# A change to a kernel

A Trainium2 kernel in raw Bass. Each change is traced through the code before it is run; then its result is given, and at the end why.

## The inputs

From the reference program:

~~~python
kernel_name = 'mk_adj_preln_d1_adj_r2_e262c9'
_drawn_inputs = setup_inputs
def setup_inputs(seed: int=0):
    np.random.seed(seed)
    _w = jnp.asarray
    def _rec_inputs():
        import jax
        import jax.numpy as jnp
        _gk = jax.random.key(seed)
        x = -0.0002422 + 1 * jax.random.normal(jax.random.fold_in(_gk, 1), (64, 128, 512), jnp.float32)
        _w = (1.0 + jnp.arange(128, dtype=jnp.float32)) ** (-0.5)
        _w = _w / _w.mean()
        _pij = jnp.clip(0.03125 * _w[:, None] * _w[None, :], 0.0, 1.0)
        _a = jax.random.uniform(jax.random.fold_in(_gk, 2), (64, 128, 128)) < _pij
        adj = _a.astype(jnp.int32)
        return (x, adj)
    x, adj = _rec_inputs()
    def _L0_gnn_setup():
        import jax, jax.numpy as jnp
        import numpy as np
        IN_DIM = 512
        OUT_DIM = 512
        BATCH = 128
        NUM_OBJS = 100
        key = jax.random.key(seed)
        k1, k2, k3, k4, k5 = jax.random.split(key, 5)
        stdv = 1.0 / np.sqrt(OUT_DIM)
        feature = jax.random.normal(k1, (BATCH, NUM_OBJS, IN_DIM), dtype=jnp.float32)
        graph = jax.random.randint(k2, (BATCH, NUM_OBJS, NUM_OBJS), 0, 2, dtype=jnp.int32)
        weight = jax.random.uniform(k3, (IN_DIM, OUT_DIM), dtype=jnp.float32, minval=-stdv, maxval=stdv)
        wq = jax.random.uniform(k4, (IN_DIM, OUT_DIM), dtype=jnp.float32, minval=-stdv, maxval=stdv)
        wk = jax.random.uniform(k5, (IN_DIM, OUT_DIM), dtype=jnp.float32, minval=-stdv, maxval=stdv)
        return {'feature': feature, 'graph': graph, 'weight': weight, 'wq': wq, 'wk': wk}
    _L0_gnn_all = _L0_gnn_setup()
    _L0_gnn_in = {k: v for k, v in _L0_gnn_all.items() if k in ('weight', 'wq', 'wk')}
    del _L0_gnn_all
    return {'x': x, 'adj': adj, 'L0_gnn_weight': _L0_gnn_in['weight'], 'L0_gnn_wq': _L0_gnn_in['wq'], 'L0_gnn_wk': _L0_gnn_in['wk']}
def setup_inputs(seed=0):
    import zlib
    import numpy as np
    out = dict(_drawn_inputs(seed))
    spreads = {}
    factors = {}
    for name, (base, spread) in spreads.items():
        noise = np.random.default_rng([zlib.crc32(name.encode()), seed]).standard_normal(out[name].shape)
        drawn = base * np.exp(spread * noise) if base else spread * noise
        out[name] = jnp.asarray(drawn.astype(out[name].dtype))
    for name, factor in factors.items():
        out[name] = (out[name] * factor).astype(out[name].dtype)
    return out
~~~

## The kernel

This version passes the check below. Parts that the changes do not touch are left out, as marked.

~~~python
import concourse.bass as bass
from concourse import mybir
from contextlib import ExitStack
def graph_attention_kernel(nc, x, adj, weight, wq, wk, out):
    F32, F16, BF16, I32 = mybir.dt.float32, mybir.dt.float16, mybir.dt.bfloat16, mybir.dt.int32
    ALU = mybir.AluOpType
    ACT = mybir.ActivationFunctionType
    AX = mybir.AxisListType
    B, N, D = x.shape
    K = D // N
    GB = 4
    G = B // GB
    HG, HD, HK = GB // 2, D // 2, K // 2
    UNROLL = 4
    LAST = G - 1
    FIRST = 2
    LOOPED = FIRST + 1
# ... lines 18 to 23 stand in the diff
    T_SCALE = 2.0 ** 15 / (H_SCALE * D * W_TOP)
    P_SCALE = 2.0 ** 14
    EXP_MASK = 0x7F800000
    INV_BITS = float(0x7F000000)
    assert N == 128 and D == 512 and B % GB == 0 and TURNS > 1 and len(REST) >= 2 and LAST % 2
    def later(g):
        return not (isinstance(g, int) and g == 0)
    S1, S2, S3, S4 = range(4)
    T1, T2, T3, T4 = range(4)
    N_P1, N_P5, N_P2, N_P6, N_P7, N_P3, N_P4 = range(1, 8)
    OPERANDS = {N_P1: ((0, 0), (0, 0)), N_P2: ((0, 1), (1, 0)), N_P3: (S4, (1, 1)), N_P4: ((1, 1), T4),
                N_P5: (S1, T1), N_P6: (S2, T2), N_P7: (S3, T3)}
    def made(g, n):
        return 7 * g + (n - 7 * FIRST)
    def made_v(g, n):
        if isinstance(g, int) and g == LAST and n in (N_P2, N_P6):
# ... lines 40 to 47 left out
    x_dram = x.rearrange("b n d -> n b d")
    adj_dram = adj.rearrange("b n m -> n b m")
    out_dram = out.rearrange("b n d -> n b d")
    ctx = ExitStack()
    with ctx:
# ... lines 53 to 56 left out
        def sem(name):
            return ctx.enter_context(nc.semaphore(name))
        x_sb = sb("x_sb", [N, UNROLL, GB, D], F32)
# ... lines 60 to 70 left out
        v_hi = sb("v_hi", [N, GB, D], F16)
        v_lo = sb("v_lo", [N, GB, D], F16)
        spare = sb("spare", [N, 4, HG, HD], F32)
        p5_t, p5_v, c22_t, c22_v = (spare[:, k].rearrange("p a b -> p (a b)") for k in range(4))
        w_sb = sb("w_sb", [N, K, D], F32)
# ... lines 76 to 90 left out
        ident = sb("ident", [N, N], F32)
# ... lines 92 to 94 left out
        w_max = sb("w_max", [N, 3, K], F32)
# ... lines 96 to 102 left out
        out_unscale = sb("out_unscale", [N, 1], F32)
        raw_stats = sb("raw_stats", [N, GB, 6], F32)
        mean_var = sb("mean_var", [N, GB, 2], F32)
        eps = sb("eps", [N, GB], F32)
        minus_one = sb("minus_one", [N, GB], F32)
        minus_half = sb("minus_half", [N, GB], F32)
        h_scale = sb("h_scale", [N, GB], F32)
        inv_std = sb("inv_std", [N, GB], F32)
        var_eps = sb("var_eps", [N, GB], F32)
        neg_mean = sb("neg_mean", [N, GB], F32)
        rstd = sb("rstd", [N, GB], F32)
        shift = sb("shift", [N, GB], F32)
# ... lines 115 to 121 left out
        p_hi = sb("p_hi", [N, GB, N], F16)
        p_lo = sb("p_lo", [N, GB, N], F16)
        bank = [pb(f"bank{k}", [N, D], F32) for k in range(7)]
        s_bank = pb("s_bank", [N, GB, N], F32)
        s_flat = s_bank[:].rearrange("p b n -> p (b n)")
        TA, TB, TE, VA, VB, VE, FREE = range(7)
        M_BANK = [bank[k][:] for k in range(K)]
        def v_bank(g):
            return M_BANK if g == 1 else [bank[VB][:], bank[VE][:], bank[FREE][:], bank[TA][:]]
        def out_bank(g):
            if isinstance(g, int) and g == 0:
                return [bank[VB][:], bank[VE][:], bank[FREE][:], s_flat]
# ... lines 134 to 145 stand in the diff
        consts_made = sem("consts_made")
        ident_made = sem("ident_made")
        top_step = sem("top_step")
        top_filled = sem("top_filled")
        w_maxed = sem("w_maxed")
# ... lines 151 to 155 left out
        wt_split = sem("wt_split")
# ... lines 157 to 166 left out
        mt_split = sem("mt_split")
# ... lines 168 to 171 left out
        t_copied = sem("t_copied")
# ... lines 173 to 176 left out
        v_hi_made = sem("v_hi_made")
        t_split = sem("t_split")
        v_split = sem("v_split")
        out_filled = sem("out_filled")
        out_read = sem("out_read")
        stats_taken = sem("stats_taken")
        meanvar_made = sem("meanvar_made")
        ln_step = sem("ln_step")
        rstd_made = sem("rstd_made")
        h_made = sem("h_made")
# ... lines 187 to 205 left out
        def turn(i, j):
            return i * (UNROLL // 2) + (j + 1) // 2
# ... lines 208 to 211 left out
        def _(sp):
            def load_x(g):
                sp.dma_start(x_sb[:, g % UNROLL], x_dram[:, g * GB:(g + 1) * GB, :]).then_inc(x_loaded[g % UNROLL], 16)
            def load_adj(g):
                sp.dma_start(adj_sb[:, g % 2], adj_dram[:, g * GB:(g + 1) * GB, :]).then_inc(adj_loaded[g % 2], 16)
            def transpose_mask(g):
                s = g % 2
                sp.wait_ge(mask_made, g + 1)
                if g >= 2:
                    sp.wait_ge(scores_read, g - 1)
                sp.dma_start_transpose(maskT[:, s], mask[:, s].rearrange("p b m -> p (b m)")).then_inc(maskT_landed[s], 16)
            def transpose_first(b, n, landed):
                sp.wait_ge(h_hi_made, b + n)
                sp.dma_start_transpose(hT_hi[:, 0, b:b + n].rearrange("p b k n -> p (b k) n"),
                                       hn_hi[:, 0, b:b + n].rearrange("p b d -> p (b d)")).then_inc(landed, 16)
                sp.wait_ge(h_split, b + n)
# ... lines 228 to 232 left out
            def transpose_h(g):
                if g >= 2:
                    sp.wait_ge(scores_filled, g - 1)
                sp.wait_ge(h_hi_made, GB * (g + 1))
                transpose_part(hT_hi, hn_hi, g % 2, 0, hT_landed)
                sp.wait_ge(h_split, GB * (g + 1))
                transpose_part(hT_lo, hn_lo, g % 2, 0, hT_landed)
            def transpose_sums(g):
                sp.wait_ge(s_hi_made, sums(g, 4))
                transpose_part(hT_hi, hn_hi, g % 2, GB, sT_landed)
                sp.wait_ge(s_split, sums(g, 4))
                transpose_part(hT_lo, hn_lo, g % 2, GB, sT_landed)
            def store(g):
                for b in range(GB):
                    sp.wait_ge(out_read, GB * g + b + 1)
                    sp.dma_start(out_dram[:, g * GB + b:g * GB + b + 1, :],
                                 x_sb[:, g % UNROLL, b:b + 1]).then_inc(stored[g % UNROLL], 16)
            def period(g):
# ... lines 251 to 253 left out
                store(g - 1)
                if g + 3 < G:
                    sp.wait_ge(stored[(g - 1) % UNROLL], 16 * GB * ((g - 1) // UNROLL + 1))
                    load_x(g + 3)
                if g + 1 < G:
                    transpose_mask(g + 1)
                if g + 3 < G:
                    load_adj(g + 3)
            for r in (0, 2):
# ... lines 263 to 270 stand in the diff
            load_x(2)
            transpose_first(0, 1, hT0_landed[0])
            transpose_first(1, 1, hT0_landed[1])
# ... lines 274 to 277 left out
            transpose_mask(1)
            load_adj(3)
            sp.wait_ge(mt_summed, 4)
# ... lines 281 to 289 stand in the diff
            nc.gpsimd.memset(eps[:], EPS).then_inc(consts_made, 1)
            nc.gpsimd.memset(minus_one[:], -1.0).then_inc(consts_made, 1)
            nc.gpsimd.memset(minus_half[:], -0.5).then_inc(consts_made, 1)
            nc.gpsimd.memset(h_scale[:], H_SCALE).then_inc(consts_made, 1)
            nc.gpsimd.memset(ones[:], 1.0).then_inc(consts_made, 1)
# ... lines 295 to 311 stand in the diff
                nc.gpsimd.tensor_tensor(hn_lo[:, s, b], h[:, b], hn_hi[:, s, b], ALU.subtract).then_inc(h_split, 1)
            def quadrant(p, q):
                return h[:, HG * p:HG * (p + 1), HD * q:HD * (q + 1)]
            def sum_s1(g):
                pool.wait_ge(h_made, GB * g + GB)
                nc.gpsimd.tensor_tensor(s32[:, S1], quadrant(1, 0), quadrant(1, 1), ALU.add).then_inc(s_made, 1)
# ... lines 318 to 325 left out
            def lo_of_sum(g, s, n, f):
                pool.wait_ge(s_hi_made, sums(g, n + 1))
                low = hn_lo[:, s, GB + f].rearrange("p (b d) -> p b d", b=HG)
                high = hn_hi[:, s, GB + f].rearrange("p (b d) -> p b d", b=HG)
# ... lines 330 to 342 left out
            def period(g, j):
                layernorm_scales(g + 2)
# ... lines 345 to 351 stand in the diff
            nc.gpsimd.tensor_tensor(wt32[:, T1], w_sb[:, 0:HK, HD:], w_sb[:, 0:HK, :HD], ALU.subtract).then_inc(wt_summed, 1)
            nc.gpsimd.tensor_tensor(wt32[:, T3], w_sb[:, HK:, HD:], w_sb[:, 0:HK, HD:], ALU.subtract).then_inc(wt_summed, 1)
            layernorm_scales(1)
            pool.wait_ge(wt_summed, 1)
            nc.gpsimd.tensor_tensor(wt32[:, T2], w_sb[:, HK:, HD:], wt32[:, T1], ALU.subtract).then_inc(wt_summed, 1)
            pool.wait_ge(wt_summed, 3)
            nc.gpsimd.tensor_tensor(wt32[:, T4], w_sb[:, HK:, :HD], wt32[:, T2], ALU.subtract).then_inc(wt_summed, 1)
# ... lines 359 to 361 left out
            nc.gpsimd.tensor_tensor(mt32[:, T1], m32[:, 0:HK, HD:], m32[:, 0:HK, :HD], ALU.subtract).then_inc(mt_summed, 1)
            nc.gpsimd.tensor_tensor(mt32[:, T3], m32[:, HK:, HD:], m32[:, 0:HK, HD:], ALU.subtract).then_inc(mt_summed, 1)
            pool.wait_ge(mt_summed, 1)
            nc.gpsimd.tensor_tensor(mt32[:, T2], m32[:, HK:, HD:], mt32[:, T1], ALU.subtract).then_inc(mt_summed, 1)
            layernorm_scales(2)
            pool.wait_ge(mt_summed, 3)
            nc.gpsimd.tensor_tensor(mt32[:, T4], m32[:, HK:, :HD], mt32[:, T2], ALU.subtract).then_inc(mt_summed, 1)
# ... lines 369 to 377 left out
            layernorm_scales(3)
            sums_of_h(3, 1)
            lows_of_sums(3, 1)
            period(FIRST, FIRST)
            with pool.Fori(0, TURNS) as i:
                for j in range(LOOPED, LOOPED + UNROLL):
                    period(i * UNROLL + j, j)
# ... lines 385 to 388 left out
        def _(act):
            for r in (1, 3):
                act.dma_start(wk_sb[:, r], wk[r * N:(r + 1) * N, :]).then_inc(wk_loaded[r], 16)
# ... lines 392 to 398 stand in the diff
                else:
                    act.wait_ge(s_made, sums(g, 0))
                nc.scalar.activation(h[:, b], x_sb[:, s, b], ACT.Relu, bias=shift[:, b:b + 1],
                                     scale=rstd[:, b:b + 1]).then_inc(h_made, 1)
            def hi_of_h(g, s, b, turns=0, sum_turns=0):
                act.wait_ge(h_made, GB * g + b + 1)
                if b == 0 and not (isinstance(turns, int) and turns == 0):
                    act.wait_ge(hT_landed[s], 2 * 16 * turns)
                if b == 0 and not (isinstance(sum_turns, int) and sum_turns == 0):
                    act.wait_ge(sT_landed[s], 2 * 16 * sum_turns)
                nc.scalar.activation(hn_hi[:, s, b], h[:, b], ACT.Copy).then_inc(h_hi_made, 1)
            def hi_of_sum(g, s, n, f):
                act.wait_ge(s_made, sums(g, n + 1))
                nc.scalar.activation(hn_hi[:, s, GB + f].rearrange("p (b d) -> p b d", b=HG), s32[:, f],
                                     ACT.Copy).then_inc(s_hi_made, 1)
            def t_quadrant(p, q):
                return tT_hi[:, HK * q:HK * (q + 1), HG * p:HG * (p + 1), :]
            def v_quadrant(p, q):
                return v_hi[:, HG * p:HG * (p + 1), HD * q:HD * (q + 1)]
            def t_view(src):
                return src.rearrange("p (c b n) -> p c b n", c=HK, b=HG)
            def v_view(src):
                return src.rearrange("p (b d) -> p b d", b=HG)
# ... lines 422 to 427 stand in the diff
                nc.scalar.activation(p5_t, bank[TE][:], ACT.Copy).then_inc(t_copied, 1)
            def copy_p1_v(g):
                act.wait_ge(v_filled, made_v(g, N_P1))
                act.wait_ge(v_split, 4 * g)
# ... lines 432 to 435 left out
            def hi_of_t11(g):
                act.wait_ge(scores_filled, g)
                act.wait_ge(t_filled, made(g, N_P2))
                nc.scalar.activation(t_quadrant(0, 0), t_view(bank[TA][:]), ACT.Copy, scale=T_SCALE).then_inc(t_hi, 1)
# ... lines 440 to 442 left out
            def hi_of_t12(g):
                act.wait_ge(t_filled, made(g, N_P3))
                nc.scalar.activation(t_quadrant(0, 1), t_view(bank[TE][:]), ACT.Copy, scale=T_SCALE).then_inc(t_hi, 1)
            def hi_of_t21(g):
                act.wait_ge(t_filled, made(g, N_P4))
                nc.scalar.activation(t_quadrant(1, 0), t_view(bank[TB][:]), ACT.Copy, scale=T_SCALE).then_inc(t_hi, 1)
            def hi_of_v11(g):
                act.wait_ge(out_filled, GB * g)
# ... lines 451 to 461 left out
            def exponentials(g):
                act.wait_ge(shift_made, g + 1)
                if later(g):
                    act.wait_ge(p_split, GB * g)
                    act.wait_ge(sum_scaled, g)
                for b in range(GB):
                    nc.scalar.activation(exps[:, b], alpha[:, b], ACT.Exp, bias=shift_max[:, b:b + 1], scale=s_unscale[:],
                                         accum_out=row_sum[:, b:b + 1]).then_inc(exp_made, 1)
            def hi_of_whole_v(g, b):
                act.wait_ge(whole_v, whole(g, b + 1))
                if later(g):
                    act.wait_ge(out_filled, GB * g)
                nc.scalar.activation(v_hi[:, b], v_bank(g)[b], ACT.Copy, scale=T_SCALE).then_inc(v_hi_made, 1)
# ... lines 475 to 480 left out
            def hi_of_p(g):
                act.wait_ge(inv_made, g + 1)
                if later(g):
                    act.wait_ge(out_filled, GB * g)
                for b in range(GB):
                    nc.scalar.activation(p_hi[:, b], exps[:, b], ACT.Copy, scale=row_inv[:, b:b + 1]).then_inc(p_hi_made, 1)
# ... lines 487 to 537 left out
            for k in range(K):
                nc.scalar.activation(w_hi[:, k], w_sb[:, k], ACT.Copy, scale=w_scale[:]).then_inc(w_hi_made, 1)
# ... lines 540 to 553 left out
            hi_of_whole_v(0, 1)
            hi_of_whole_t(0, 1)
            hi_of_whole_v(0, 2)
# ... lines 557 to 565 left out
            hi_of_whole_v(0, 3)
            act.wait_ge(hT0_landed[0], 2 * 16)
            hi_of_h(2, 0, 0)
            act.wait_ge(hT0_landed[1], 2 * 16)
# ... lines 570 to 579 stand in the diff
            for f in range(4):
                nc.scalar.activation(mt_hi[:, f], mt32[:, f], ACT.Copy).then_inc(mt_hi_made, 1)
            hi_of_whole_t(1, 1)
            hi_of_sum(2, 0, 0, S1)
            hi_of_sum(2, 0, 1, S3)
            hi_of_whole_t(1, 2)
            hi_of_whole_t(1, 3)
            hi_of_sum(2, 0, 2, S2)
# ... lines 588 to 605 stand in the diff
            with act.Fori(0, TURNS) as i:
                for j in range(LOOPED, LOOPED + UNROLL):
                    period(i + j // UNROLL, j % UNROLL)
            for g in REST:
                period(g // UNROLL, g % UNROLL, nxt2=g + 2 < G)
            copy_p1_t(LAST)
            exponentials(LAST - 1)
# ... lines 613 to 620 left out
            exponentials(LAST)
# ... lines 622 to 624 left out
            hi_of_v22(LAST)
            hi_of_v21(LAST)
        @block.vector
# ... lines 628 to 636 stand in the diff
            def t_quadrant(dst, p, q):
                return dst[:, HK * q:HK * (q + 1), HG * p:HG * (p + 1), :]
            def v_quadrant(dst, p, q):
                return dst[:, HG * p:HG * (p + 1), HD * q:HD * (q + 1)]
            def lo_of_t(g, n, src, p, q):
                vec.wait_ge(t_hi, 4 * g + n + 1)
                nc.vector.scalar_tensor_tensor(t_quadrant(tT_lo, p, q), src.rearrange("p (c b n) -> p c b n", c=HK, b=HG),
                                               T_SCALE, t_quadrant(tT_hi, p, q), ALU.mult, ALU.subtract).then_inc(t_split, 1)
            def lo_of_v(g, n, src, p, q):
                vec.wait_ge(v_hi_made, 4 * g + n + 1)
                nc.vector.scalar_tensor_tensor(v_quadrant(v_lo, p, q), src.rearrange("p (b d) -> p b d", b=HG),
                                               T_SCALE, v_quadrant(v_hi, p, q), ALU.mult, ALU.subtract).then_inc(v_split, 1)
            def sum_x_t(g):
                vec.wait_ge(t_filled, made(g, N_P6))
                vec.wait_ge(t_copied, done(g, 2))
                nc.vector.tensor_tensor(bank[TE][:], bank[TB][:], p5_t, ALU.add).then_inc(t_summed, 1)
            def sum_c22_t(g):
                vec.wait_ge(t_filled, made(g, N_P7))
                nc.vector.tensor_tensor(c22_t, bank[TB][:], p5_t, ALU.add).then_inc(t_summed, 1)
            def sum_x_v(g):
                vec.wait_ge(v_filled, made_v(g, N_P6))
                vec.wait_ge(v_copied, done(g, 2))
                nc.vector.tensor_tensor(bank[VE][:], bank[VB][:], p5_v, ALU.add).then_inc(v_summed, 1)
            def sum_c22_v(g):
                vec.wait_ge(v_filled, made_v(g, N_P7))
                nc.vector.tensor_tensor(c22_v, bank[VB][:], p5_v, ALU.add).then_inc(v_summed, 1)
            def make_mask(g, s, loads):
                vec.wait_ge(adj_loaded[s], 16 * loads)
                if not isinstance(g, int) or g > 1:
                    vec.wait_ge(maskT_landed[s], 16 * (loads - 1))
                nc.vector.tensor_scalar(mask[:, s], adj_sb[:, s], 0.0, None, ALU.not_equal).then_inc(mask_made, 1)
            def softmax_shift(g, s, loads):
                vec.wait_ge(scores_filled, g + 1)
                vec.wait_ge(maskT_landed[s], 16 * loads)
                if later(g):
                    vec.wait_ge(exp_made, GB * g)
                nc.vector.scalar_tensor_tensor(alpha[:], s_bank[:], 0.0, maskT[:, s], ALU.max,
                                               ALU.mult).then_inc(scores_read, 1)
# ... lines 675 to 677 left out
                nc.vector.tensor_scalar(shift_max[:], row_max[:], s_unscale[:], -1.0, ALU.mult,
                                        ALU.mult).then_inc(shift_made, 1)
            def softmax_sum(g):
                vec.wait_ge(exp_made, GB * g + GB)
                nc.vector.tensor_scalar(row_sum_s[:], row_sum[:], 1.0 / P_SCALE, None,
                                        ALU.mult).then_inc(sum_scaled, 1)
                vec.wait_ge(sum_scaled, g + 1)
# ... lines 685 to 692 stand in the diff
            def residual(g, s, b):
                vec.wait_ge(out_filled, GB * g + b + 1)
                nc.vector.scalar_tensor_tensor(x_sb[:, s, b], out_bank(g)[b], out_unscale[:], x_sb[:, s, b],
                                               ALU.mult, ALU.add).then_inc(out_read, 1)
            def period(i, j, nxt=True, nxt2=True):
                g = i * UNROLL + j
                def stats2(b):
                    stats(g + 2, (j + 2) % UNROLL, i + (j + 2) // UNROLL + 1, b)
                softmax_shift(g - 1, (j + 1) % 2, i * (UNROLL // 2) + (j + 1) // 2)
# ... lines 702 to 705 left out
                if nxt2:
                    stats2(2)
                    stats2(3)
                    vec.wait_ge(stats_taken, GB * (g + 2) + GB)
# ... lines 710 to 718 left out
                for b in range(GB):
                    residual(g - 1, (j - 1) % UNROLL, b)
# ... lines 721 to 724 left out
                lo_of_t(g, 2, bank[TE][:], 0, 1)
                lo_of_t(g, 3, bank[TB][:], 1, 0)
# ... lines 727 to 729 left out
            def lo_of_whole_v(g, b):
                vec.wait_ge(v_hi_made, GB * g + b + 1)
                nc.vector.scalar_tensor_tensor(v_lo[:, b], v_bank(g)[b], T_SCALE, v_hi[:, b], ALU.mult,
                                               ALU.subtract).then_inc(v_split, 1)
            def lo_of_whole_t(g, c):
# ... lines 735 to 740 stand in the diff
                mean_variance(g, b)
            def lo_of_wt(f):
                vec.wait_ge(wt_hi_made, f + 1)
                nc.vector.scalar_tensor_tensor(wt_lo[:, f], wt32[:, f], w_scale[:], wt_hi[:, f], ALU.mult,
                                               ALU.subtract).then_inc(wt_split, 1)
            def lo_of_mt(f):
                vec.wait_ge(mt_hi_made, f + 1)
                nc.vector.tensor_tensor(mt_lo[:, f], mt32[:, f], mt_hi[:, f], ALU.subtract).then_inc(mt_split, 1)
            def weight_max(w, dst):
                nc.vector.tensor_reduce(dst, w, AX.X, ALU.max, apply_absolute_value=True).then_inc(w_maxed, 1)
            for r in range(K):
                vec.wait_ge(wk_loaded[r], 16)
                weight_max(wk_sb[:, r], w_max[:, 2, r:r + 1])
            for r in range(K):
# ... lines 755 to 771 stand in the diff
            nc.vector.tensor_scalar(w_top2[:], w_top[:], 2.0 ** -60, 2.0 ** 60, ALU.max,
                                    ALU.min).then_inc(scale_step, 1)
            vec.wait_ge(scale_step, 2)
# ... lines 775 to 777 left out
            nc.vector.tensor_scalar(ipow2[:].bitcast(I32), pow2[:].bitcast(I32), -1.0, INV_BITS, ALU.mult,
                                    ALU.add).then_inc(scale_step, 1)
            vec.wait_ge(scale_step, 4)
            w_factor, m_factor = W_TOP / 2, W_TOP / (4 * D)
            nc.vector.tensor_scalar(w_scale[:], ipow2[:, 0:1], w_factor, None, ALU.mult).then_inc(scale_step, 1)
            vec.wait_ge(scale_step, 5)
            for k in range(K):
                vec.wait_ge(w_hi_made, k + 1)
                nc.vector.scalar_tensor_tensor(w_lo[:, k], w_sb[:, k], w_scale[:], w_hi[:, k], ALU.mult,
                                               ALU.subtract).then_inc(w_split, 1)
            nc.vector.scalar_tensor_tensor(m_scale[:], ipow2[:, 1:2], m_factor, ipow2[:, 2:3], ALU.mult,
                                           ALU.mult).then_inc(scale_step, 1)
            nc.vector.tensor_scalar(out_unscale[:], pow2[:, 0:1], 1.0 / (P_SCALE * H_SCALE * T_SCALE * w_factor), None,
# ... lines 791 to 798 stand in the diff
                nc.vector.scalar_tensor_tensor(m_lo[:, k], M_BANK[k], m_scale[:], m_hi[:, k], ALU.mult,
                                               ALU.subtract).then_inc(m_split, 1)
            make_mask(0, 0, 1)
            make_mask(1, 1, 1)
            for b in range(GB):
                stats_all(2, 2, b)
            lo_of_whole_t(0, 0)
            lo_of_whole_v(0, 0)
            lo_of_whole_v(0, 1)
            lo_of_whole_t(0, 1)
            lo_of_whole_v(0, 2)
            lo_of_wt(0)
            lo_of_wt(1)
            lo_of_whole_t(0, 2)
            lo_of_whole_t(0, 3)
            lo_of_whole_v(0, 3)
            vec.wait_ge(scale_step, SCALE_STEPS)
            softmax_shift(0, 0, 1)
            lo_of_wt(2)
# ... lines 818 to 839 stand in the diff
                    period(i + j // UNROLL, j % UNROLL)
            for g in REST:
                period(g // UNROLL, g % UNROLL, nxt=g + 1 < G, nxt2=g + 2 < G)
            softmax_shift(LAST - 1, (LAST - 1) % 2, (LAST - 1) // 2 + 1)
            softmax_sum(LAST - 1)
            lo_of_p(LAST - 1)
            sum_x_t(LAST)
            lo_of_t(LAST, 0, bank[TA][:], 0, 0)
            sum_c22_t(LAST)
            lo_of_t(LAST, 1, c22_t, 1, 1)
            lo_of_t(LAST, 2, bank[TE][:], 0, 1)
            for b in range(HG):
                residual(LAST - 1, (LAST - 1) % UNROLL, b)
            lo_of_t(LAST, 3, bank[TB][:], 1, 0)
            for b in range(HG, GB):
                residual(LAST - 1, (LAST - 1) % UNROLL, b)
            softmax_shift(LAST, LAST % 2, LAST // 2 + 1)
            sum_x_v(LAST)
# ... lines 858 to 869 stand in the diff
                if isinstance(a, tuple):
                    return part[:, s, HG * a[0]:HG * (a[0] + 1), HK * a[1]:HK * (a[1] + 1)]
                return part[:, s, GB + a].rearrange("p (b k) n -> p b k n", b=HG)
            def right(part, sums, b):
                if isinstance(b, tuple):
                    return part[:, HK * b[0]:HK * (b[0] + 1), HD * b[1]:HD * (b[1] + 1)]
                return sums[:, b]
            def product_t(s, n, dst, first):
# ... lines 878 to 880 left out
                for c in range(HK):
                    o = dst[:, c * HD:(c + 1) * HD].rearrange("p (b n) -> p b n", b=HG)
                    cols = slice(c * N, (c + 1) * N)
                    for k in range(HK):
                        nc.tensor.matmul(o, bh[:, k, cols], ah[:, :, k], start=first and c == 0 and k == 0, stop=False,
# ... lines 886 to 913 left out
            def product_out(g, b):
                dst = out_bank(g)[b]
                nc.tensor.matmul(dst, p_hi[:, b], v_hi[:, b], start=True, stop=False)
                nc.tensor.matmul(dst, p_hi[:, b], v_lo[:, b], start=False, stop=False)
                nc.tensor.matmul(dst, p_lo[:, b], v_hi[:, b], start=False, stop=True).then_inc(out_filled, 1)
            def outs(g):
                pe.wait_ge(p_split, GB * g + GB)
                product_out(g, 0)
                pe.wait_ge(scores_read, g + 1)
                product_out(g, 1)
                pe.wait_ge(t_split, 4 * g + 5)
# ... lines 925 to 956 stand in the diff
            def transpose_wk(r):
                pe.wait_ge(wk_loaded[r], 16)
                if r >= 2:
                    pe.wait_ge(wkT_copied, r - 1)
                for k in range(K):
                    last = nc.tensor.transpose(wT_bank[r % 2][:, k], wk_sb[:, r, k * N:(k + 1) * N], ident[:])
                last.then_inc(wkT_filled, 1)
            def transpose_wq(r):
# ... lines 965 to 969 left out
                for k in range(K):
                    last = nc.tensor.transpose(wT_bank[r % 2][:, k], wq_sb[:, r, k * N:(k + 1) * N], ident[:])
                last.then_inc(wqT_filled, 1)
            def product_m(c, ks=range(K)):
                pe.wait_ge(wkT_copied, K)
                pe.wait_ge(wqT_copied, c + 1)
                for k in ks:
                    last = nc.tensor.matmul(M_BANK[c], wqT[:, k, c], wkT[:, k], start=k == 0,
                                            stop=k == K - 1)
                if k == K - 1:
                    last.then_inc(m_filled, 1)
            def whole_product_v(g, b):
                s, dst = g % 2, v_bank(g)[b]
                for k in range(K):
                    if g == 0 and b == 0:
                        pe.wait_ge(w_split, k + 1)
                    nc.tensor.matmul(dst, hT_hi[:, s, b, k], w_hi[:, k], start=k == 0, stop=False)
                    nc.tensor.matmul(dst, hT_hi[:, s, b, k], w_lo[:, k], start=False, stop=False)
                    last = nc.tensor.matmul(dst, hT_lo[:, s, b, k], w_hi[:, k], start=False, stop=k == K - 1)
                last.then_inc(whole_v, 1)
            def whole_product_t(g, c):
                s, cols = g % 2, slice(c * N, (c + 1) * N)
                for k in range(K):
                    nc.tensor.matmul(M_BANK[c], m_hi[:, k, cols], hT_hi[:, s, 0:GB, k], start=k == 0, stop=False)
                    nc.tensor.matmul(M_BANK[c], m_hi[:, k, cols], hT_lo[:, s, 0:GB, k], start=False, stop=False)
                    last = nc.tensor.matmul(M_BANK[c], m_lo[:, k, cols], hT_hi[:, s, 0:GB, k], start=False,
# ... lines 996 to 1009 stand in the diff
            pe.wait_ge(top_step, 3)
            pe.wait_ge(consts_made, 5)
            nc.tensor.matmul(top_bank[:, N:N + 3], ones[:], top_diag[:], start=True, stop=True).then_inc(top_filled, 1)
            product_m(2, range(2, K))
            product_m(3)
# ... lines 1015 to 1024 left out
            pe.wait_ge(v_split, GB)
# ... lines 1026 to 1030 left out
            for b in range(GB):
                product_out(0, b)
            for b in range(GB):
                pe.wait_ge(t_split, K + b + 1)
# ... lines 1035 to 1043 stand in the diff
            pe.wait_ge(hT_landed[s], 2 * 16 * turns)
            product_t(s, N_P1, bank[TA][:], True)
            pe.wait_ge(sT_landed[s], 2 * 16 * sum_turns)
            product_t(s, N_P5, bank[TE][:], True)
            pe.wait_ge(v_split, GB * LAST)
            product_v(s, N_P1, bank[VA][:], True)
            pe.wait_ge(t_copied, done(LAST, 1))
            product_t(s, N_P2, bank[TA][:], False)
            product_t(s, N_P6, bank[TB][:], False)
            product_v(s, N_P5, bank[VE][:], True)
            pe.wait_ge(t_summed, done(LAST, 1))
            product_t(s, N_P7, bank[TB][:], False)
            product_t(s, N_P3, bank[TE][:], False)
            pe.wait_ge(t_summed, done(LAST, 2))
            product_t(s, N_P4, bank[TB][:], False)
            outs(LAST - 1)
            pe.wait_ge(out_read, GB * LAST - 2)
# ... lines 1061 to 1067 left out
            pe.wait_ge(v_summed, done(LAST, 2))
            product_v(s, N_P4, bank[VB][:], False)
            pe.wait_ge(out_read, GB * LAST)
# ... lines 1071 to 1077 stand in the diff
    import concourse.bacc as _bacc
    from concourse import mybir as _mybir
    from concourse.bass_utils import run_bass_kernel_spmd as _run
# ... lines 1081 to 1091 left out
~~~

## The check

Each version is built for the chip and then run in the instruction-level simulator with its race detector on. The run must end, and the outputs must be finite and agree with the reference within bounds. A version can fail by a data race, a semaphore race, a deadlock, NaN or inf, wrong values, a read of memory that it has not written, or a refusal by the build. The simulator fills memory that was never written with NaN and refuses most reads of bytes that still belong to an earlier tile.

## Change 1, to the kernel above

~~~diff
--- before.py
+++ after.py
@@ -18,6 +18,7 @@
     TURNS = (LAST - 2 - LOOPED) // UNROLL
     REST = range(LOOPED + TURNS * UNROLL, LAST)
     SCALE_STEPS = 8
+    WARM = 12
     EPS = 1e-5
     H_SCALE = 2.0 ** 10
     W_TOP = 2.0 ** 13
@@ -134,12 +135,14 @@
             if isinstance(g, int) and g == LAST:
                 return [bank[TB][:], bank[TE][:], bank[TA][:], bank[FREE][:]]
             return [bank[FREE][:], s_flat, bank[TA][:], bank[FREE][:]]
+        last_half = [bank[FREE][:, :HD], s_flat[:, :HD]]
         wT_bank = [bank[VB][:].rearrange("p (k n) -> p k n", k=K), bank[VE][:].rearrange("p (k n) -> p k n", k=K)]
         top_bank = bank[FREE]
+        x0_loaded = [sem(f"x0_loaded{k}") for k in range(2)]
         x_loaded = [sem(f"x_loaded{s}") for s in range(UNROLL)]
         adj_loaded = [sem(f"adj_loaded{s}") for s in range(2)]
         stored = [sem(f"stored{s}") for s in range(UNROLL)]
-        w_loaded = sem("w_loaded")
+        w_loaded = [sem(f"w_loaded{k}") for k in range(2)]
         wq_loaded = [sem(f"wq_loaded{r}") for r in range(K)]
         wk_loaded = [sem(f"wk_loaded{r}") for r in range(K)]
         ident_zeroed = sem("ident_zeroed")
@@ -263,8 +266,10 @@
                 sp.dma_start(wk_sb[:, r], wk[r * N:(r + 1) * N, :]).then_inc(wk_loaded[r], 16)
             for r in (0, 2):
                 sp.dma_start(wq_sb[:, r], wq[r * N:(r + 1) * N, :]).then_inc(wq_loaded[r], 16)
-            load_x(0)
-            sp.dma_start(w_sb[:], weight.rearrange("(k p) d -> p k d", p=N)).then_inc(w_loaded, 16)
+            for b in (0, HG):
+                sp.dma_start(x_sb[:, 0, b:b + HG], x_dram[:, b:b + HG, :]).then_inc(x0_loaded[b // HG], 16)
+            for k in (0, HK):
+                sp.dma_start(w_sb[:, k:k + HK], weight.rearrange("(k p) d -> p k d", p=N)[:, k:k + HK]).then_inc(w_loaded[k // HK], 16)
             load_adj(0)
             load_x(1)
             load_adj(1)
@@ -281,9 +286,16 @@
             load_x(3)
             for g in range(1, G):
                 period(g)
-            store(LAST)
+            for b in range(GB - 1):
+                sp.wait_ge(out_read, GB * LAST + b + 1)
+                sp.dma_start(out_dram[:, GB * LAST + b:GB * LAST + b + 1, :],
+                             x_sb[:, LAST % UNROLL, b:b + 1]).then_inc(stored[LAST % UNROLL], 16)
+            for f in range(2):
+                sp.wait_ge(out_read, B + f)
+                sp.dma_start(out_dram[:, B - 1, HD * f:HD * (f + 1)],
+                             x_sb[:, LAST % UNROLL, GB - 1, HD * f:HD * (f + 1)]).then_inc(stored[LAST % UNROLL], 16)
             for s in range(UNROLL):
-                sp.wait_ge(stored[s], 16 * B // UNROLL)
+                sp.wait_ge(stored[s], 16 * (B // UNROLL + (s == LAST % UNROLL)))
         @block.gpsimd
         def _(pool):
             nc.gpsimd.memset(ident[:], 0.0).then_inc(ident_zeroed, 1)
@@ -295,17 +307,27 @@
             pool.wait_ge(ident_zeroed, 1)
             nc.gpsimd.affine_select(out=ident[:], in_=ident[:], compare_op=ALU.not_equal, fill=1.0, base=0,
                                     pattern=[[-1, N]], channel_multiplier=1).then_inc(ident_made, 1)
+            def first_scales(f):
+                c = slice(HG * f, HG * (f + 1))
+                pool.wait_ge(meanvar_made, HG * (f + 1))
+                nc.gpsimd.tensor_tensor(var_eps[:, c], mean_var[:, c, 1], eps[:, c], ALU.add).then_inc(ln_step, 1)
+                nc.gpsimd.tensor_tensor(neg_mean[:, c], mean_var[:, c, 0], minus_one[:, c], ALU.mult).then_inc(ln_step, 1)
+                pool.wait_ge(ln_step, 4 * f + 2)
+                nc.gpsimd.tensor_tensor(inv_std[:, c], var_eps[:, c], minus_half[:, c], ALU.pow).then_inc(ln_step, 1)
+                pool.wait_ge(ln_step, 4 * f + 3)
+                nc.gpsimd.tensor_tensor(rstd[:, c], inv_std[:, c], h_scale[:, c], ALU.mult).then_inc(ln_step, 1)
+                pool.wait_ge(ln_step, 4 * f + 4)
+                nc.gpsimd.tensor_tensor(shift[:, c], neg_mean[:, c], rstd[:, c], ALU.mult).then_inc(rstd_made, 1)
             def layernorm_scales(g):
                 pool.wait_ge(meanvar_made, GB * g + GB)
-                if later(g):
-                    pool.wait_ge(h_made, GB * g)
+                pool.wait_ge(h_made, GB * g)
                 nc.gpsimd.tensor_tensor(var_eps[:], mean_var[:, :, 1], eps[:], ALU.add).then_inc(ln_step, 1)
                 nc.gpsimd.tensor_tensor(neg_mean[:], mean_var[:, :, 0], minus_one[:], ALU.mult).then_inc(ln_step, 1)
-                pool.wait_ge(ln_step, 4 * g + 2)
+                pool.wait_ge(ln_step, 4 * g + 6)
                 nc.gpsimd.tensor_tensor(inv_std[:], var_eps[:], minus_half[:], ALU.pow).then_inc(ln_step, 1)
-                pool.wait_ge(ln_step, 4 * g + 3)
+                pool.wait_ge(ln_step, 4 * g + 7)
                 nc.gpsimd.tensor_tensor(rstd[:], inv_std[:], h_scale[:], ALU.mult).then_inc(ln_step, 1)
-                pool.wait_ge(ln_step, 4 * g + 4)
+                pool.wait_ge(ln_step, 4 * g + 8)
                 nc.gpsimd.tensor_tensor(shift[:], neg_mean[:], rstd[:], ALU.mult).then_inc(rstd_made, 1)
             def lo_of_h(g, s, b):
                 pool.wait_ge(h_hi_made, GB * g + b + 1)
@@ -345,7 +367,8 @@
                 sums_of_h(g + 2, j % 2)
                 lows_of_sums(g + 2, j % 2)
             pool.wait_ge(consts_made, 5)
-            layernorm_scales(0)
+            first_scales(0)
+            first_scales(1)
             for b in range(GB):
                 lo_of_h(0, 0, b)
             pool.wait_ge(w_split, K)
@@ -392,7 +415,7 @@
             for r in (1, 3):
                 act.dma_start(wq_sb[:, r], wq[r * N:(r + 1) * N, :]).then_inc(wq_loaded[r], 16)
             def normalise_h(g, s, b):
-                act.wait_ge(rstd_made, g + 1)
+                act.wait_ge(rstd_made, 1 if isinstance(g, int) and g == 0 and b < HG else g + 2)
                 if isinstance(g, int) and g <= FIRST:
                     if g > 0:
                         act.wait_ge(h_split, GB * (g - 1) + b + 1)
@@ -422,6 +445,8 @@
             def copy_p1_t(g):
                 act.wait_ge(t_filled, made(g, N_P1))
                 act.wait_ge(t_split, 4 * g)
+                if isinstance(g, int) and g == FIRST:
+                    act.wait_ge(v_split, GB + TB + 1)
                 nc.scalar.activation(bank[TB][:], bank[TA][:], ACT.Copy).then_inc(t_copied, 1)
             def copy_p5_t(g):
                 act.wait_ge(t_filled, made(g, N_P5))
@@ -570,10 +595,10 @@
             hi_of_h(2, 0, 1)
             normalise_h(2, 2, 2)
             normalise_h(2, 2, 3)
-            exponentials(0)
             act.wait_ge(hT0_landed[2], 2 * 16)
             hi_of_h(2, 0, 2)
             hi_of_h(2, 0, 3)
+            exponentials(0)
             hi_of_p(0)
             hi_of_whole_t(1, 0)
             act.wait_ge(mt_summed, 4)
@@ -588,18 +613,18 @@
             hi_of_sum(2, 0, 3, S4)
             hi_of_whole_v(1, 0)
             normalise_h(3, 3, 0)
+            hi_of_h(3, 1, 0, turn(0, 1))
             normalise_h(3, 3, 1)
             hi_of_whole_v(1, 1)
-            hi_of_h(3, 1, 0, turn(0, 1))
             hi_of_h(3, 1, 1)
             normalise_h(3, 3, 2)
             hi_of_whole_v(1, 2)
             hi_of_h(3, 1, 2)
             normalise_h(3, 3, 3)
             hi_of_h(3, 1, 3)
+            hi_of_whole_v(1, 3)
             hi_of_sum(3, 1, 0, S1)
             hi_of_sum(3, 1, 1, S3)
-            hi_of_whole_v(1, 3)
             hi_of_sum(3, 1, 2, S2)
             hi_of_sum(3, 1, 3, S4)
             period(0, FIRST)
@@ -628,9 +653,9 @@
         def _(vec):
             def stats(g, s, loads, b):
                 if b == 0:
-                    vec.wait_ge(x_loaded[s], 16 * loads)
+                    vec.wait_ge(x_loaded[s], 16 * (loads - (s == 0)))
                     if later(g):
-                        vec.wait_ge(rstd_made, g)
+                        vec.wait_ge(rstd_made, g + 1)
                 nc.vector.bn_stats(raw_stats[:, b], x_sb[:, s, b]).then_inc(stats_taken, 1)
             def mean_variance(g, b):
                 nc.vector.bn_aggr(mean_var[:, b], raw_stats[:, b]).then_inc(meanvar_made, 1)
@@ -685,8 +710,8 @@
                 if later(g):
                     vec.wait_ge(p_hi_made, GB * g)
                 nc.vector.reciprocal(row_inv[:], row_sum_s[:]).then_inc(inv_made, 1)
-            def lo_of_p(g):
-                for b in range(GB):
+            def lo_of_p(g, graphs=range(GB)):
+                for b in graphs:
                     vec.wait_ge(p_hi_made, GB * g + b + 1)
                     nc.vector.scalar_tensor_tensor(p_lo[:, b], exps[:, b], row_inv[:, b:b + 1], p_hi[:, b], ALU.mult,
                                                    ALU.subtract).then_inc(p_split, 1)
@@ -735,6 +760,12 @@
                 vec.wait_ge(t_hi, K * g + c + 1)
                 nc.vector.scalar_tensor_tensor(tT_lo[:, c], M_BANK[c].rearrange("p (b n) -> p b n", b=GB), T_SCALE,
                                                tT_hi[:, c], ALU.mult, ALU.subtract).then_inc(t_split, 1)
+            def stats_first(b):
+                if b % HG == 0:
+                    vec.wait_ge(x0_loaded[b // HG], 16)
+                nc.vector.bn_stats(raw_stats[:, b], x_sb[:, 0, b]).then_inc(stats_taken, 1)
+                vec.wait_ge(stats_taken, b + 1)
+                mean_variance(0, b)
             def stats_all(g, s, b):
                 stats(g, s, 1, b)
                 vec.wait_ge(stats_taken, GB * g + b + 1)
@@ -755,17 +786,17 @@
                 vec.wait_ge(wq_loaded[r], 16)
                 weight_max(wq_sb[:, r], w_max[:, 1, r:r + 1])
             for b in range(GB):
-                stats_all(0, 0, b)
-            vec.wait_ge(w_loaded, 16)
-            weight_max(w_sb[:], w_max[:, 0])
-            vec.wait_ge(w_maxed, 2 * K + 1)
+                stats_first(b)
+            for k in range(2):
+                vec.wait_ge(w_loaded[k], 16)
+                weight_max(w_sb[:, HK * k:HK * (k + 1)], w_max[:, 0, HK * k:HK * (k + 1)])
+            vec.wait_ge(w_maxed, 2 * K + 2)
             nc.vector.tensor_reduce(w_top[:], w_max[:], AX.X, ALU.max).then_inc(top_step, 1)
             vec.wait_ge(top_filled, 1)
             nc.vector.tensor_reduce(top_col[:], top_bank[0:3, 0:N], AX.X, ALU.max).then_inc(top_step, 1)
             vec.wait_ge(top_step, 2)
             nc.vector.tensor_scalar(top_diag[:], ident[0:3, 0:3], top_col[:], None, ALU.mult).then_inc(top_step, 1)
             stats_all(1, 1, 0)
-            stats_all(1, 1, 1)
             vec.wait_ge(top_filled, 2)
             nc.vector.tensor_copy(w_top[:], top_bank[:, N:N + 3]).then_inc(scale_step, 1)
             vec.wait_ge(scale_step, 1)
@@ -791,8 +822,8 @@
                                     ALU.mult).then_inc(scale_step, 1)
             nc.vector.scalar_tensor_tensor(s_unscale[:], pow2[:, 1:2], 1.0 / (H_SCALE ** 2 * T_SCALE * m_factor),
                                            pow2[:, 2:3], ALU.mult, ALU.mult).then_inc(scale_step, 1)
-            stats_all(1, 1, 2)
-            stats_all(1, 1, 3)
+            for b in range(1, GB):
+                stats_all(1, 1, b)
             vec.wait_ge(scale_step, 6)
             for k in range(K):
                 vec.wait_ge(m_hi_made, k + 1)
@@ -818,22 +849,25 @@
             softmax_sum(0)
             lo_of_p(0)
             lo_of_whole_t(1, 0)
-            lo_of_wt(3)
-            for b in range(GB):
-                stats_all(3, 3, b)
             lo_of_whole_t(1, 1)
+            stats_all(3, 3, 0)
+            stats_all(3, 3, 1)
             lo_of_whole_t(1, 2)
+            stats_all(3, 3, 2)
+            stats_all(3, 3, 3)
             lo_of_whole_t(1, 3)
             for b in range(GB):
                 residual(0, 0, b)
+            make_mask(2, 0, 2)
             lo_of_mt(0)
+            lo_of_whole_v(1, 0)
             lo_of_mt(1)
-            lo_of_whole_v(1, 0)
+            lo_of_whole_v(1, 1)
+            lo_of_wt(3)
+            lo_of_whole_v(1, 2)
             lo_of_mt(2)
+            lo_of_whole_v(1, 3)
             lo_of_mt(3)
-            make_mask(2, 0, 2)
-            for b in range(1, GB):
-                lo_of_whole_v(1, b)
             period(0, FIRST)
             with vec.Fori(0, TURNS) as i:
                 for j in range(LOOPED, LOOPED + UNROLL):
@@ -858,12 +892,18 @@
             softmax_sum(LAST)
             sum_c22_v(LAST)
             lo_of_v(LAST, 0, bank[VA][:], 0, 0)
-            lo_of_p(LAST)
+            lo_of_p(LAST, range(HG))
             lo_of_v(LAST, 1, bank[VE][:], 0, 1)
+            lo_of_p(LAST, range(HG, GB))
             lo_of_v(LAST, 2, c22_v, 1, 1)
             lo_of_v(LAST, 3, bank[VB][:], 1, 0)
-            for b in range(GB):
+            for b in range(GB - 1):
                 residual(LAST, LAST % UNROLL, b)
+            for f in range(2):
+                vec.wait_ge(out_filled, B + f)
+                o = x_sb[:, LAST % UNROLL, GB - 1, HD * f:HD * (f + 1)]
+                nc.vector.scalar_tensor_tensor(o, last_half[f], out_unscale[:], o,
+                                               ALU.mult, ALU.add).then_inc(out_read, 1)
         @block.tensor
         def _(pe):
             def left(part, s, a):
@@ -925,32 +965,47 @@
                 product_out(g, 2)
                 pe.wait_ge(out_read, GB * g + 1)
                 product_out(g, 3)
+            def first_use(g, split, f):
+                if g == FIRST:
+                    pe.wait_ge(split, f + 1)
             def period(i, j):
                 g = i * UNROLL + j
                 s = j % 2
                 pe.wait_ge(hT_landed[s], 2 * 16 * turn(i, j))
+                if g == FIRST:
+                    pe.wait_ge(v_split, GB + TA + 1)
                 product_t(s, N_P1, bank[TA][:], True)
                 pe.wait_ge(sT_landed[s], 2 * 16 * sum_turn(i, j))
+                if g == FIRST:
+                    pe.wait_ge(v_split, GB + TE + 1)
+                first_use(g, mt_split, T1)
                 product_t(s, N_P5, bank[TE][:], True)
                 pe.wait_ge(v_split, 4 * g)
                 product_v(s, N_P1, bank[VA][:], True)
+                first_use(g, wt_split, T1)
                 product_v(s, N_P5, bank[VE][:], True)
                 pe.wait_ge(t_copied, done(g, 1))
                 product_t(s, N_P2, bank[TA][:], False)
+                first_use(g, mt_split, T2)
                 product_t(s, N_P6, bank[TB][:], False)
                 pe.wait_ge(v_copied, done(g, 1))
                 product_v(s, N_P2, bank[VA][:], False)
+                first_use(g, wt_split, T2)
                 product_v(s, N_P6, bank[VB][:], False)
                 outs(g - 1)
                 pe.wait_ge(t_summed, done(g, 1))
+                first_use(g, mt_split, T3)
                 product_t(s, N_P7, bank[TB][:], False)
                 pe.wait_ge(v_summed, done(g, 1))
+                first_use(g, wt_split, T3)
                 product_v(s, N_P7, bank[VB][:], False)
                 product_t(s, N_P3, bank[TE][:], False)
                 pe.wait_ge(t_summed, done(g, 2))
+                first_use(g, mt_split, T4)
                 product_t(s, N_P4, bank[TB][:], False)
                 product_v(s, N_P3, bank[VE][:], False)
                 pe.wait_ge(v_summed, done(g, 2))
+                first_use(g, wt_split, T4)
                 product_v(s, N_P4, bank[VB][:], False)
                 pe.wait_ge(out_read, GB * g - 2)
                 scores(g, s)
@@ -996,14 +1051,18 @@
                                             stop=k == K - 1)
                 last.then_inc(whole_t, 1)
             pe.wait_ge(ident_made, 1)
+            for k in range(WARM):
+                nc.tensor.transpose(top_bank[:, N * (k % K):N * (k % K + 1)], ident[:], ident[:])
             for r in range(K):
                 transpose_wk(r)
             transpose_wq(0)
+            product_m(0, range(2))
             transpose_wq(1)
-            product_m(0)
+            product_m(0, range(2, K))
             transpose_wq(2)
+            product_m(1, range(2))
             transpose_wq(3)
-            product_m(1)
+            product_m(1, range(2, K))
             pe.wait_ge(top_step, 1)
             nc.tensor.transpose(top_bank[0:3, 0:N], w_top[:], ident[:]).then_inc(top_filled, 1)
             product_m(2, range(2))
@@ -1035,9 +1094,6 @@
                 whole_product_v(1, b)
             pe.wait_ge(out_read, GB)
             scores(1, 1, quadrants=False)
-            pe.wait_ge(v_split, GB + TE + 1)
-            pe.wait_ge(mt_split, 4)
-            pe.wait_ge(wt_split, 4)
             for g in range(FIRST, LAST):
                 period(g // UNROLL, g % UNROLL)
             s, turns, sum_turns = LAST % 2, turn(LAST // UNROLL, LAST % UNROLL), sum_turn(LAST // UNROLL, LAST % UNROLL)
@@ -1071,7 +1127,13 @@
             for b in range(GB):
                 pe.wait_ge(p_split, GB * LAST + b + 1)
                 pe.wait_ge(v_split, GB * LAST + (2 if b < HG else 4))
-                product_out(LAST, b)
+                if b < GB - 1:
+                    product_out(LAST, b)
+            for f in range(2):
+                dst, cols = last_half[f], slice(HD * f, HD * (f + 1))
+                nc.tensor.matmul(dst, p_hi[:, b], v_hi[:, b, cols], start=True, stop=False)
+                nc.tensor.matmul(dst, p_hi[:, b], v_lo[:, b, cols], start=False, stop=False)
+                nc.tensor.matmul(dst, p_lo[:, b], v_hi[:, b, cols], start=False, stop=True).then_inc(out_filled, 1)
 _INS = ["x", "adj", "L0_gnn_weight", "L0_gnn_wq", "L0_gnn_wk"]
 def kernel(**inputs):
     import numpy as _np
~~~

### Trace

1. Inventory, in diff order.
 - `WARM = 12`; `last_half` on bank FREE and `s_flat`, 256 columns each; semaphores `x0_loaded[2]` and `w_loaded[2]`.
 - SP: the x(0) and weight loads are cut in two; the last graph is stored in halves; the final `stored` count changes.
 - Pool: `first_scales(f)`; `ln_step` offsets of `layernorm_scales` change.
 - ACT: `normalise_h` threshold, extra `v_split` wait in `copy_p1_t`, reordered `exponentials(0)`, `hi_of_h(3,1,0)`, `hi_of_whole_v(1,3)`.
 - Vector: `x_loaded` and `rstd_made` thresholds, partial `lo_of_p`, `stats_first`, two weight maxima, reordered prologue, last residual in halves.
 - PE: `first_use`, per-bank `v_split` waits, warm-up transposes, `product_m` halves, three waits removed, last output in halves.

2. Layer-norm counts. `first_scales(0)` waits `meanvar_made` 2, adds two to `ln_step`, waits 2, 3, 4, then makes `rstd_made` 1. `first_scales(1)` waits `meanvar_made` 4, then `ln_step` 6, 7, 8, and makes `rstd_made` 2. `layernorm_scales(1)` starts at 8; its waits are 4+6=10, 11, 12. For g=2 they are 14, 15, 16, and for g=15, 66, 67, 68. After group g `rstd_made` is g+2. `normalise_h` waits 1 for graphs 0 and 1, 2 for graphs 2 and 3, and g+2 later. The counts agree.

3. Can group 1 overwrite statistics still in use? `stats(1)` waits `rstd_made` 2, reached after both halves have read `mean_var`. `layernorm_scales(1)` waits `h_made` 4, so ACT has finished with `rstd` and `shift`. Every layer-norm step on Pool that reads an earlier step's result has an `ln_step` wait, which the Trainium skill's GPSIMD page requires across cores.

4. x loads. Group 0 now increments `x0_loaded`, so `x_loaded[0]` first rises for group 4. There j=2, i=0 gives loads 2, and `16 * (loads - (s == 0))` is 16. Group 12 has loads 4 and waits 48; groups 4, 8, 12 supply 48. Slots 1 to 3 subtract zero. Vector waits on each half at b=0 and b=2. ACT follows `rstd_made`, behind those waits, and `residual(0)` runs on Vector later.

5. Weights. Each half has its own 16. The reduction reads [128,2,512] and writes [128,2]. `w_maxed` is 4+4+2=10, equal to `2 * K + 2`. The `w_max` layout is unchanged. Its consumers follow Vector's reduction or `w_split`.

6. Warm-up. Twelve fp32 transposes write 128-column pieces of FREE after `ident_made`. Nothing else uses FREE until PE's own `w_top` transpose, which increments `top_filled`. The Trainium skill's tensor page states that matmuls start and complete in program order, so the later write wins. The bank is 512 columns wide; the largest end is 512.

7. `product_m(0, range(2))` stands before `transpose_wq(1)`. Does it wait on something behind it? It needs `wkT_copied` 4 and `wqT_copied` 1, both from transposes already issued. `product_m(1, range(2))` needs 2, with wq 0, 1, 2 issued. The interposed transposes write VB or VE, while the groups are open in TA and TB, so no `start` clears their bits. The copying code is left out; nothing printed makes a first copy depend on a second transpose.

8. Removed waits: `v_split` GB+TE+1=7, `mt_split` 4, `wt_split` 4. PE's period takes Python integers, so `g == FIRST` holds at the first call. At g=2, P1 writes TA after `v_split` 5, the end of Vector's read of `M_BANK[0]`. P5 writes TE after 7. VA is written after 8. VB and VE held outputs of group 0, and PE waited `out_read` 4 before `scores(1)`.

9. Bank TB: P6 goes to TB, but ACT writes it earlier in `copy_p1_t`. The old 7 at PE covered that. P1 now guarantees only 5, so graph 1 of `lo_of_whole_v(1, 1)` could still be reading TB. ACT's new `v_split` GB+TB+1=6 covers exactly that reader. P6 with `start` false finds bits set by the whole-product matmuls in all 512 columns, as it must to accumulate.

10. Low halves of the summed weights. `OPERANDS` gives P5 T1, P6 T2, P7 T3, P4 T4; P1, P2, P3 take quadrants on the right. `first_use` waits 1, 2, 3, 4 stand before those products for both t and v. Vector issues `lo_of_mt` 0,1,2,3 and `lo_of_wt` 0,1,2,3 in that order, and each waits for its high half. The definitions of `wt32` and `mt32` are left out, so overlap with `spare` cannot be examined; none is printed.

11. Prologue cycles. Vector's `stats_all(3, 3, 0)` waits `rstd_made` 4, from `layernorm_scales(2)`, needing `meanvar_made` 12 and `h_made` 8, both earlier. `lo_of_whole_t(1, 1)` needs ACT after `mt_summed` 4, which Pool makes after those same scales. `make_mask(2,0,2)` needs adj 2 and `maskT_landed[0]` 16; SP gets them from mask 0, though that load line is left out. ACT's `hi_of_h(3,1,0)` waits `hT_landed[1]` 32, group 1's transposes, needed already by `whole_product_v(1)`. `exponentials(0)` now follows `hT0_landed[2]`, which depends on group 0's transposes and not on the softmax. Delaying `hi_of_sum(3)` past `hi_of_whole_v(1,3)` only delays Pool; that V needs PE and `lo_of_whole_t(1,3)`, neither needing group 3 sums. No cycle forms.

12. Tail on ACT/Vector: `lo_of_p(LAST)` gives `p_split` 62, then 64 after `lo_of_v` 1. PE's waits for b=0,1 are 61, 62 and `v_split` 62; for b=2,3 they are 63, 64 and 64. All are reached.

13. Last output. The loop leaves b=3. Three `product_out` calls bring `out_filled` to 63; halves bring 64 and 65, matching Vector's `B + f`. `out_read` likewise gives 64, 65 for SP. FREE's old contents were read by `out_read` 60, waited by PE. The scores in `s_bank` were read in `softmax_shift(LAST)`, which precedes `p_split`. While Vector reads FREE, PE writes `s_bank`, another bank. Slot 3 receives 16 plus 1 stores: 272, equal to the final wait; others 256. DRAM halves are disjoint.

14. Weighing. The riskiest new access is ACT's copy into TB at g=2, closed by `act.wait_ge(v_split, GB + TB + 1)`. The PE reads of the low sums are closed by `first_use`. What remains is unseen aliasing or an unseen user of a renumbered semaphore. No printed line yields a fault, so the forecast is that the check will be passed.

Verdict before the run: it passes the check (chance of passing: 84 in 100).

### Result

The version passed the check. It also gave the right result on a Trainium2 chip.

## Why change 1 passed

A near version failed with a data race:

~~~text
PsumBankConflict: PSUM bank conflict (core 0): Activation WRITE(bank1) and the earlier DVE READ(bank1) both use PSUM bank 1, partitions 0-31, and nothing orders them: the earlier instruction is DVE instruction #96 and engine Activation is only synchronized with DVE instructions through #94.
[cut]
~~~

From that version to this one:

~~~diff
--- before.py
+++ after.py
@@ -136,4 +136,5 @@
                 return [bank[TB][:], bank[TE][:], bank[TA][:], bank[FREE][:]]
             return [bank[FREE][:], s_flat, bank[TA][:], bank[FREE][:]]
+        last_half = [bank[FREE][:, :HD], s_flat[:, :HD]]
         wT_bank = [bank[VB][:].rearrange("p (k n) -> p k n", k=K), bank[VE][:].rearrange("p (k n) -> p k n", k=K)]
         top_bank = bank[FREE]
@@ -445,4 +446,6 @@
                 act.wait_ge(t_filled, made(g, N_P1))
                 act.wait_ge(t_split, 4 * g)
+                if isinstance(g, int) and g == FIRST:
+                    act.wait_ge(v_split, GB + TB + 1)
                 nc.scalar.activation(bank[TB][:], bank[TA][:], ACT.Copy).then_inc(t_copied, 1)
             def copy_p5_t(g):
@@ -900,5 +903,5 @@
                 vec.wait_ge(out_filled, B + f)
                 o = x_sb[:, LAST % UNROLL, GB - 1, HD * f:HD * (f + 1)]
-                nc.vector.scalar_tensor_tensor(o, out_bank(LAST)[GB - 1][:, HD * f:HD * (f + 1)], out_unscale[:], o,
+                nc.vector.scalar_tensor_tensor(o, last_half[f], out_unscale[:], o,
                                                ALU.mult, ALU.add).then_inc(out_read, 1)
         @block.tensor
@@ -1128,5 +1131,5 @@
                     product_out(LAST, b)
             for f in range(2):
-                dst, cols = out_bank(LAST)[b][:, HD * f:HD * (f + 1)], slice(HD * f, HD * (f + 1))
+                dst, cols = last_half[f], slice(HD * f, HD * (f + 1))
                 nc.tensor.matmul(dst, p_hi[:, b], v_hi[:, b, cols], start=True, stop=False)
                 nc.tensor.matmul(dst, p_hi[:, b], v_lo[:, b, cols], start=False, stop=False)
~~~

The weakest place is bank TB at g=2. The change drops PE's single wait `pe.wait_ge(v_split, GB + TE + 1)`, value 7, before period 2. P1 now needs only `GB + TA + 1`, value 5, so bank 0 is free while Vector may still run `lo_of_whole_v(1, 1)`, which reads `M_BANK[1]`, bank TB. ACT's `copy_p1_t(2)` then writes bank TB. Its `t_split` wait of 8 is met by `lo_of_whole_t(1, 3)`, issued earlier, and `t_filled` carries only v_split 5. The added `act.wait_ge(v_split, GB + TB + 1)`, value 6, is exactly that reader's increment.

The near version lacks it. Its message names an Activation write and a DVE read of bank 1, with ACT ordered through #94 but not #96. The printed Vector order `lo_of_whole_v(1, 0)`, `lo_of_mt(1)`, `lo_of_whole_v(1, 1)` fits #94 to #96; the pair is likely, since the message prints no names.

The near version also put both last halves in one bank. Vector could read half 0 while PE wrote half 1; `last_half` uses FREE and `s_flat` instead. That conflict was not run on its own. The rule is the message's, and the Trainium skill's PSUM page agrees: two engines on one bank and quadrant must be ordered, reads included.

The trace in hindsight. Step 9 decided it: it found that P1 now guarantees only 5, that graph 1 of `lo_of_whole_v` could still read TB, and that the wait for 6 covers it. Step 13 closed the last-half risk by noting that `s_bank` is another bank. Steps 7, 10 and 11 rested partly on left-out lines: the weight-transpose copies, the definitions of `wt32` and `mt32`, and the third adjacency load. The pass settles those doubts for the simulator, and the stated right result on the chip agrees.

To carry over. When one wait before a phase is split into per-bank waits on one engine, list every other engine that writes those PSUM banks early in the phase, and check that each is ordered after the last reader of its own bank.
